# Graph attention layer followed by a three-layer gated graph recurrent network

A Trainium2 kernel in raw Bass, and a series of changes to it. Each change is traced through the code, then its result is given.

For each batch the kernel normalises the 1024 nodes, computes masked attention one tile of 128 rows at a time, aggregates, and then runs three GRU layers over the neighbour sums. The five engines work from separate streams in one `nc.Block()`, and every order between them is a semaphore wait on a running count. `run` overlaps batches: while `body` runs the GRU of batch b, it does the attention of batch b + 1 and the preparation of batch b + 2, with `Fori` covering all but the last two batches. The two GRU halves share the PSUM banks `ps_hn`, `ps_r`, `ps_z` and `ps_in`, and the result of half c is written into `out_sb[c]`, a view of `nn[c]`, and stored from there by the sync engine. `setup` adds one to `out_done` and to each `stored[c]`, so the waits on these carry an extra one.

## The inputs

The reference program's inputs, by name, type and shape:

~~~text
x: float32 [8, 1024, 128]
adj: int32 [8, 1024, 1024]
L0_gnn_W: float32 [128, 128]
L0_gnn_a: float32 [256, 1]
L1_gnn_weight: float32 [3, 128, 128]
L1_gnn_w_ih: float32 [384, 128]
L1_gnn_w_hh: float32 [384, 128]
L1_gnn_b_ih: float32 [384]
L1_gnn_b_hh: float32 [384]
~~~

## The kernel

This version passes the check below.

~~~python
from contextlib import ExitStack
import concourse.bass as bass
from concourse import mybir
F32 = mybir.dt.float32
F32R = mybir.dt.float32r
I32 = mybir.dt.int32
ALU = mybir.AluOpType
ACT = mybir.ActivationFunctionType
P = 128
SLOPE = 0.2
NEG_BIG = -9000000000000000.0
LN_EPS = 1e-5
FLT_BIG = 3.0e38
def gat_gru_kernel(nc, x, adj, gat_w, gat_a, layer_w, w_ih, w_hh, b_ih, b_hh, out):
    B, N, F = x.shape
    L = layer_w.shape[0]
    T = N // P
    HALF = N // 2
    TH = T // 2
    assert F == P and HALF == 512 and L == 3 and B % 2 == 0 and B >= 4
    QS = 2 * L
    QH = 2 * (L - 1)
    U = 3
    TA = 4
    x_v = x.rearrange("b (t p) f -> b p t f", p=P)
    adj_v = adj.rearrange("b (t p) n -> b t p n", p=P)
    out_v = out.rearrange("b (c t p) f -> b c p t f", p=P, c=2)
    with ExitStack() as ctx:
        def sb(name, shape, dt=F32):
            return ctx.enter_context(nc.sbuf_tensor(name, [P, *shape], dt))
        def bank(name):
            return ctx.enter_context(nc.psum_tensor(name, [P, HALF], F32))
        def sem(name):
            return ctx.enter_context(nc.semaphore(name))
        ident = sb("ident", [P])
        minus_half = sb("minus_half", [T])
        w0_in = sb("w0_in", [F])
        rows_in = ctx.enter_context(nc.sbuf_tensor("rows_in", [8, F], F32))
        vec = sb("vec", [8])
        a_in, bih_in, bhh_in = vec[:, 0:2], vec[:, 2:5], vec[:, 5:8]
        a_rep = sb("a_rep", [2 + P])
        whhT = sb("whhT", [3 * F])
        cT = sb("cT", [L, 3 * F])
        wa = sb("wa", [2 + P])
        b_sum = sb("b_sum", [3])
        b_rz = sb("b_rz", [3])
        b_hn = sb("b_hn", [3])
        x_nat = [sb(f"x_nat{i}", [T, F]) for i in range(2)]
        adj_in = [sb(f"adj_in{t}", [N], I32) for t in range(TA)]
        edges = [sb(f"edges{i}", [T, N], F32R) for i in range(2)]
        stats = sb("stats", [T, 6])
        mv = sb("mv", [T, 2])
        rstd = sb("rstd", [T])
        wh = sb("wh", [T, F])
        ej = sb("ej", [N])
        ei = sb("ei", [T, 2])
        neg = [sb(f"neg{i}", [N]) for i in range(2)]
        score = [sb(f"score{i}", [N]) for i in range(U)]
        nmax = sb("nmax", [T])
        rowsum = sb("rowsum", [T])
        rinv = sb("rinv", [T])
        score_setup = score[0]
        probT = sb("probT", [T, HALF])
        xn = probT[:, 0:2, :].rearrange("p a (t f) -> p (a t) f", f=F)
        hT = probT[:, 2:4, :].rearrange("p a n -> p (a n)")
        wl_in, wih_in, whh_in = probT[:, 4, 0:L * F], probT[:, 5, 0:3 * F], probT[:, 6, 0:3 * F]
        wT, wihT = score_setup[:, 0:(1 + L) * F], score_setup[:, (1 + L) * F:(4 + L) * F]
        aggT = sb("aggT", [HALF])
        att = sb("att", [TH, F])
        att_e = sb("att_e", [TH, F])
        x1 = [sb(f"x1_{i}", [T, F]) for i in range(2)]
        stats2 = sb("stats2", [TH, 6])
        mv2 = sb("mv2", [TH, 2])
        rstd2 = sb("rstd2", [TH])
        xn2 = sb("xn2", [TH, F])
        h0_hi = sb("h0_hi", [T, F], F32R)
        h0_lo = sb("h0_lo", [T, F], F32R)
        h0T = sb("h0T", [N])
        h_hi = sb("h_hi", [T, F], F32R)
        h_lo = sb("h_lo", [T, F], F32R)
        hkT = sb("hkT", [N])
        gT = [sb(f"gT{c}", [HALF]) for c in range(2)]
        hnb = [sb(f"hnb{c}", [HALF]) for c in range(2)]
        tr = [sb(f"tr{c}", [HALF]) for c in range(2)]
        tz = [sb(f"tz{c}", [HALF]) for c in range(2)]
        nn = [sb(f"nn{c}", [HALF]) for c in range(2)]
        pre = tr
        dd = [sb(f"dd{c}", [HALF]) for c in range(2)]
        out_sb = [nn[c][:].rearrange("p (t f) -> p t f", f=F) for c in range(2)]
        ps_g = [bank("ps_g0"), bank("ps_g1")]
        ps_hn, ps_r, ps_z, ps_in = bank("ps_hn"), bank("ps_r"), bank("ps_z"), bank("ps_in")
        ps_x = [bank("ps_x0"), bank("ps_x1")]
        ps_t = [ps_hn, ps_r]
        w_loaded, x_loaded = sem("w_loaded"), sem("x_loaded")
        adj_loaded = [sem(f"adj_loaded{t}") for t in range(TA)]
        stored = [sem(f"stored{c}") for c in range(2)]
        const_done, setup_pe, setup_dve = sem("const_done"), sem("setup_pe"), sem("setup_dve")
        stats_done, mv_done, vare_done = sem("stats_done"), sem("mv_done"), sem("vare_done")
        rstd_done, xn_done = sem("rstd_done"), sem("xn_done")
        xnT_ps, hT_done = sem("xnT_ps"), sem("hT_done")
        wh_ps, wh_done, ej_ps, ej_done = sem("wh_ps"), sem("wh_done"), sem("ej_ps"), sem("ej_done")
        ei_ps, ei_done = sem("ei_ps"), sem("ei_done")
        mask01_done, neg_done, edges_done = sem("mask01_done"), sem("neg_done"), sem("edges_done")
        sum_done, leaky_done, max_done = sem("sum_done"), sem("leaky_done"), sem("max_done")
        exp_done, probT_ps = sem("exp_done"), sem("probT_ps")
        probT_act, probT_dve = sem("probT_act"), sem("probT_dve")
        agg_ps, aggT_done, att_ps, rinv_done = sem("agg_ps"), sem("aggT_done"), sem("att_ps"), sem("rinv_done")
        att_done, attmin_done, atte_done = sem("att_done"), sem("attmin_done"), sem("atte_done")
        elu_done, x1_done = sem("elu_done"), sem("x1_done")
        stats2_done, mv2_done, vare2_done = sem("stats2_done"), sem("mv2_done"), sem("vare2_done")
        rstd2_done, xn2_done = sem("rstd2_done"), sem("xn2_done")
        h0_hi_done, h0_lo_done = sem("h0_hi_done"), sem("h0_lo_done")
        h0T_ps, h0T_done = sem("h0T_ps"), sem("h0T_done")
        g_ps, g_done = sem("g_ps"), sem("g_done")
        hn_ps, r_ps, z_ps, in_ps = sem("hn_ps"), sem("r_ps"), sem("z_ps"), sem("in_ps")
        hnb_done, tr_done, tz_done, n_done = sem("hnb_done"), sem("tr_done"), sem("tz_done"), sem("n_done")
        rh_done, pre_done, d_done = sem("rh_done"), sem("pre_done"), sem("d_done")
        zd_done, hk_done = sem("zd_done"), sem("hk_done")
        hk_ps, hi_done, lo_done, out_done = sem("hk_ps"), sem("hi_done"), sem("lo_done"), sem("out_done")
        JOBS = ([("xnT", c, hT_done, 2, c + 1) for c in range(2)]
                + [("wh", c, wh_done, 2, c + 1) for c in range(2)]
                + [("ej", c, ej_done, 2, c + 1) for c in range(2)]
                + [("ei", 0, ei_done, 1, 1)])
        def prob_jobs(t):
            return [("probT", 2 * t, probT_act, T, t + 1), ("probT", 2 * t + 1, probT_dve, T, t + 1)]
        for t in range(T):
            JOBS += prob_jobs(t)
            if t == TH - 1:
                JOBS += [("agg", 0, aggT_done, 2, 1)]
            if t == TH:
                JOBS += [("att", 0, att_done, 2, 1)]
            if t == T - 2:
                JOBS += [("h0T", 0, h0T_done, 2, 1)]
        JOBS += [("agg", 1, aggT_done, 2, 2), ("att", 1, att_done, 2, 2), ("h0T", 1, h0T_done, 2, 2)]
        JOB = {(kind, k): n for n, (kind, k, _, _, _) in enumerate(JOBS)}
        NJ = len(JOBS)
        assert NJ % 2 == 1
        def bank_of(kind, k, par):
            return ps_x[(JOB[kind, k] + par) % 2]
        def adj_count(b, t):
            return b * (16 * T // TA) + 16 * (t // TA + 1)
        def cols(c):
            return slice(c * HALF, (c + 1) * HALF)
        def tile_cols(t):
            return slice(t * P, (t + 1) * P)
        def wait_apart(eng, *waits):
            regs = count_regs[eng.engine]
            for reg, (_, n) in zip(regs, waits):
                eng.reg_mov(reg, n)
            eng.wait_ge(const_done, 2)
            for reg, (s, _) in zip(regs, waits):
                eng.wait_ge(s, reg)
        def run(eng, first, body):
            first()
            with eng.Fori(0, (B - 2) // 2) as i:
                body(i * 2, 0, True, True)
                body(i * 2 + 1, 1, True, True)
            body(B - 2, 0, True, False)
            body(B - 1, 1, False, False)
        count_regs = {e.engine: [e.alloc_register(f"{k}_count{i}") for i in range(2)]
                      for k, e in (("dve", nc.vector), ("pool", nc.gpsimd))}
        block = ctx.enter_context(nc.Block())
        @block.sync
        def _(sp):
            sp.dma_start(x_nat[0][:], x_v[0]).then_inc(x_loaded, 16)
            weights = [(w0_in[:], gat_w), (rows_in[0:2, :], gat_a.rearrange("(k p) o -> k (p o)", p=P)),
                       (wl_in.rearrange("p (l e) -> p l e", l=L), layer_w.rearrange("l d e -> d l e")),
                       (wih_in.rearrange("p (g f) -> p g f", g=3), w_ih.rearrange("(g p) f -> p g f", p=P)),
                       (whh_in.rearrange("p (g f) -> p g f", g=3), w_hh.rearrange("(g p) f -> p g f", p=P)),
                       (rows_in[2:5, :], b_ih.rearrange("(g p) -> g p", p=P)),
                       (rows_in[5:8, :], b_hh.rearrange("(g p) -> g p", p=P))]
            for dst, src in weights:
                sp.dma_start(dst, src).then_inc(w_loaded, 16)
            for t in range(TA):
                sp.dma_start(adj_in[t][:], adj_v[0, t]).then_inc(adj_loaded[t], 16)
            sp.wait_ge(x_loaded, 16)
            sp.dma_start(x_nat[1][:], x_v[1]).then_inc(x_loaded, 16)
            def load_adj(b, t):
                sp.wait_ge(edges_done, b * T + t - TA + 1)
                sp.wait_ge(mask01_done, b * T + t - TA + 1)
                sp.dma_start(adj_in[t % TA][:], adj_v[b, t]).then_inc(adj_loaded[t % TA], 16)
            for t in range(TA, T):
                load_adj(0, t)
            for t in range(TA):
                load_adj(1, t)
            def body(b, par, attend, prepare):
                if prepare:
                    sp.wait_ge(x1_done, b * 2 + 2)
                    sp.wait_ge(x_loaded, b * 16 + 32)
                    sp.dma_start(x_nat[par][:], x_v[b + 2]).then_inc(x_loaded, 16)
                if attend:
                    for t in range(TA, T):
                        load_adj(b + 1, t)
                if prepare:
                    for t in range(TA):
                        load_adj(b + 2, t)
                for c in range(2):
                    sp.wait_ge(out_done, b * 2 + c + 2)
                    sp.dma_start(out_v[b, c], out_sb[c]).then_inc(stored[c], 16)
            run(sp, lambda: None, body)
            for c in range(2):
                sp.wait_ge(stored[c], 16 * B + 1)
        @block.gpsimd
        def _(pool):
            pool.memset(minus_half[:], -0.5)
            pool.memset(ident[:], 0.0).then_inc(const_done, 1)
            pool.wait_ge(const_done, 1)
            pool.affine_select(out=ident[:], in_=ident[:], compare_op=ALU.not_equal, fill=1.0, base=0,
                               pattern=[[-1, P]], channel_multiplier=1).then_inc(const_done, 1)
            pool.wait_ge(const_done, 2)
            def rstd_of(dst, var, k, got, n, added, done):
                wait_apart(pool, (got, n))
                pool.tensor_scalar(dst, var, LN_EPS, 1.0, ALU.add, ALU.mult).then_inc(added, 1)
                pool.wait_ge(added, n)
                pool.tensor_tensor(dst, dst, minus_half[:, 0:k], ALU.pow).then_inc(done, 1)
            def rstd1(b):
                rstd_of(rstd[:], mv[:, :, 1], T, mv_done, b + 1, vare_done, rstd_done)
            def rstd2_half(b, c):
                rstd_of(rstd2[:], mv2[:, :, 1], TH, mv2_done, b * 2 + c + 1, vare2_done, rstd2_done)
            def mask(b, t, first):
                waits = [(adj_loaded[t % TA], adj_count(b, t))]
                if not (first and t < 2):
                    waits += [(max_done, b * T + t - 1)]
                wait_apart(pool, *waits)
                pool.tensor_scalar(neg[t % 2][:], adj_in[t % TA][:], 1.0, 0.0, ALU.min, ALU.max).then_inc(mask01_done, 1)
                wait_apart(pool, (mask01_done, b * T + t + 1))
                pool.tensor_scalar(neg[t % 2][:], neg[t % 2][:], -1.0, -NEG_BIG, ALU.add,
                                   ALU.mult).then_inc(neg_done, 1)
            def h_minus_n(b, l, c):
                src = h0T if l == 0 else hkT
                pool.wait_ge(n_done, b * QS + 2 * l + c + 1)
                pool.tensor_tensor(dd[c][:], src[:, cols(c)], nn[c][:], ALU.subtract).then_inc(d_done, 1)
            def first():
                rstd1(0)
                for t in range(T):
                    mask(0, t, True)
                for c in range(2):
                    rstd2_half(0, c)
                rstd1(1)
            def body(b, par, attend, prepare):
                for l in range(L):
                    if attend:
                        mask(b + 1, 3 * l, False)
                        if 3 * l + 1 < T:
                            mask(b + 1, 3 * l + 1, False)
                        if l == L - 1:
                            rstd2_half(b + 1, 0)
                    h_minus_n(b, l, 0)
                    h_minus_n(b, l, 1)
                    if attend:
                        if 3 * l + 2 < T:
                            mask(b + 1, 3 * l + 2, False)
                if attend:
                    rstd2_half(b + 1, 1)
                if prepare:
                    rstd1(b + 2)
            run(pool, first, body)
        @block.scalar
        def _(act):
            def hT_half(b, par, c):
                act.wait_ge(xnT_ps, b * 2 + c + 1)
                act.activation(hT[:, cols(c)], bank_of("xnT", c, par)[:], ACT.Relu).then_inc(hT_done, 1)
            def ej_half(b, par, c):
                act.wait_ge(ej_ps, b * 2 + c + 1)
                act.activation(ej[:, cols(c)], bank_of("ej", c, par)[:], ACT.Copy).then_inc(ej_done, 1)
            def add_ei(b, t, first=False):
                act.wait_ge(ej_done, b * 2 + 2)
                act.wait_ge(ei_done, b + 1)
                if not (first and t < U):
                    act.wait_ge(probT_ps, (b * T + t - U + 1) * 2)
                act.activation(score[t % U][:], ej[:], ACT.Identity, bias=ei[:, t, 0:1]).then_inc(sum_done, 1)
            def exp_tile(b, t):
                act.wait_ge(max_done, b * T + t + 1)
                act.activation(score[t % U][:], score[t % U][:], ACT.Exp, bias=nmax[:, t:t + 1], scale=-1.0,
                               accum_out=rowsum[:, t:t + 1]).then_inc(exp_done, 1)
            def probT_tile(b, par, t):
                act.wait_ge(probT_ps, (b * T + t) * 2 + 1)
                act.activation(probT[:, 0:TH, tile_cols(t % TH)],
                               bank_of("probT", 2 * t, par)[:].rearrange("p (j i) -> p j i", j=TH),
                               ACT.Copy).then_inc(probT_act, 1)
            def aggT_half(b, par, c):
                act.wait_ge(agg_ps, b * 2 + c + 1)
                act.activation(aggT[:], bank_of("agg", c, par)[:], ACT.Copy).then_inc(aggT_done, 1)
            def elu_exp(b, c):
                act.wait_ge(attmin_done, b * 2 + c + 1)
                act.activation(att_e[:], att_e[:], ACT.Exp).then_inc(atte_done, 1)
            def h0T_half(b, par, c):
                act.wait_ge(h0T_ps, b * 2 + c + 1)
                act.activation(h0T[:, cols(c)], bank_of("h0T", c, par)[:], ACT.Relu).then_inc(h0T_done, 1)
            def g_half(b, l, c):
                act.wait_ge(g_ps, b * QS + 2 * l + c + 1)
                act.activation(gT[c][:], ps_g[c][:], ACT.Copy).then_inc(g_done, 1)
            def gates(b, l, c):
                n = b * QS + 2 * l + c + 1
                act.wait_ge(hn_ps, n)
                act.activation(hnb[c][:], ps_hn[:], ACT.Identity, bias=b_hn[:, 2:3], scale=0.5).then_inc(hnb_done, 1)
                act.wait_ge(r_ps, n)
                act.activation(tr[c][:], ps_r[:], ACT.Tanh, bias=b_rz[:, 0:1], scale=0.5).then_inc(tr_done, 1)
                act.wait_ge(z_ps, n)
                act.activation(tz[c][:], ps_z[:], ACT.Tanh, bias=b_rz[:, 1:2], scale=0.5).then_inc(tz_done, 1)
            def n_gate(b, l, c):
                if l == 0:
                    act.wait_ge(stored[c], b * 16 + 1)
                act.wait_ge(pre_done, b * QS + 2 * l + c + 1)
                act.activation(nn[c][:], pre[c][:], ACT.Tanh, bias=bih_in[:, 2:3]).then_inc(n_done, 1)
            def hi_half(b, l, c):
                act.wait_ge(hk_ps, b * QS + 2 * l + c + 1)
                act.activation(h_hi[:, c * TH:(c + 1) * TH, :], ps_t[c][:].rearrange("p (t f) -> p t f", t=TH),
                               ACT.Copy).then_inc(hi_done, 1)
            def position(b, par, t, first=False):
                if t + 1 < T:
                    add_ei(b, t + 1, first)
                if t >= 1:
                    probT_tile(b, par, t - 1)
                if t < T:
                    exp_tile(b, t)
                if t == TH:
                    aggT_half(b, par, 0)
                if t == TH + 1:
                    elu_exp(b, 0)
                if t == T - 1:
                    h0T_half(b, par, 0)
                if t == T:
                    aggT_half(b, par, 1)
                    elu_exp(b, 1)
                    h0T_half(b, par, 1)
            def prepare_batch(b, par, first=False):
                hT_half(b, par, 0)
                hT_half(b, par, 1)
                ej_half(b, par, 0)
                ej_half(b, par, 1)
                add_ei(b, 0, first)
            def first():
                act.wait_ge(setup_dve, 9)
                prepare_batch(0, 0, True)
                for t in range(T + 1):
                    position(0, 0, t, True)
                prepare_batch(1, 1)
            def body(b, par, attend, prepare):
                for l in range(L):
                    if attend:
                        position(b + 1, 1 - par, 3 * l)
                    if l > 0:
                        hi_half(b, l - 1, 1)
                    g_half(b, l, 0)
                    g_half(b, l, 1)
                    gates(b, l, 0)
                    if attend:
                        position(b + 1, 1 - par, 3 * l + 1)
                    n_gate(b, l, 0)
                    gates(b, l, 1)
                    n_gate(b, l, 1)
                    if attend and l < L - 1:
                        position(b + 1, 1 - par, 3 * l + 2)
                    if l < L - 1:
                        hi_half(b, l, 0)
                if attend:
                    position(b + 1, 1 - par, T)
                if prepare:
                    prepare_batch(b + 2, par)
            run(act, first, body)
        @block.vector
        def _(dve):
            def setup():
                dve.wait_ge(setup_pe, 1)
                dve.tensor_copy(vec[:], ps_in[:, 0:8]).then_inc(setup_dve, 1)
                dve.sem_inc(out_done, 1)
                dve.sem_inc(stored[0], 1)
                dve.sem_inc(stored[1], 1)
                dve.wait_ge(setup_dve, 1)
                dve.tensor_copy(a_rep[:, 0:2], a_in[:, 0:1].broadcast_to([P, 2])).then_inc(setup_dve, 1)
                dve.tensor_copy(a_rep[:, 2:2 + P], a_in[:, 1:2].broadcast_to([P, P])).then_inc(setup_dve, 1)
                dve.tensor_tensor(b_sum[:], bih_in, bhh_in, ALU.add).then_inc(setup_dve, 1)
                dve.tensor_scalar(b_hn[:], bhh_in, 0.5, None, ALU.mult).then_inc(setup_dve, 1)
                dve.wait_ge(setup_pe, 2)
                dve.tensor_copy(wT, ps_g[0][:]).then_inc(setup_dve, 1)
                dve.wait_ge(setup_pe, 3)
                dve.tensor_copy(wihT, ps_g[1][:, 0:3 * F]).then_inc(setup_dve, 1)
                dve.wait_ge(setup_pe, 4)
                dve.tensor_copy(whhT[:], ps_hn[:, 0:3 * F]).then_inc(setup_dve, 1)
                dve.wait_ge(setup_dve, 4)
                dve.tensor_scalar(b_rz[:], b_sum[:], 0.5, None, ALU.mult).then_inc(setup_dve, 1)
                for l, bk in enumerate((ps_r, ps_z, ps_in)):
                    dve.wait_ge(setup_pe, 5 + l)
                    dve.tensor_copy(cT[:, l, :], bk[:, 0:3 * F]).then_inc(setup_dve, 1)
                dve.wait_ge(setup_pe, 8)
                dve.tensor_copy(wa[:], ps_g[0][:, 0:2 + P]).then_inc(setup_dve, 1)
            def norm1(b, par):
                dve.wait_ge(x_loaded, b * 16 + 16)
                for t in range(T):
                    last = dve.bn_stats(stats[:, t, :], x_nat[par][:, t, :])
                last.then_inc(stats_done, 1)
                wait_apart(dve, (stats_done, b + 1))
                for t in range(T):
                    last = dve.bn_aggr(mv[:, t, :], stats[:, t, :])
                last.then_inc(mv_done, 1)
            def norm1_apply(b, par, first=False):
                dve.wait_ge(rstd_done, b + 1)
                if not first:
                    dve.wait_ge(agg_ps, b * 2)
                for t in range(T):
                    last = dve.tensor_scalar(xn[:, t, :], x_nat[par][:, t, :], mv[:, t, 0:1], rstd[:, t:t + 1],
                                             ALU.subtract, ALU.mult)
                last.then_inc(xn_done, 1)
            def wh_half(b, par, c):
                dve.wait_ge(wh_ps, b * 2 + c + 1)
                dve.tensor_copy(wh[:, c * TH:(c + 1) * TH, :],
                                bank_of("wh", c, par)[:].rearrange("p (t f) -> p t f", t=TH)).then_inc(wh_done, 1)
            def ei_copy(b, par):
                dve.wait_ge(ei_ps, b + 1)
                dve.tensor_copy(ei[:], bank_of("ei", 0, par)[:, 0:2 * T].rearrange("p (t k) -> p t k", k=2)
                                ).then_inc(ei_done, 1)
            def scores(b, par, t):
                u = score[t % U]
                dve.wait_ge(sum_done, b * T + t + 1)
                dve.scalar_tensor_tensor(u[:], u[:], SLOPE, u[:], ALU.mult, ALU.max).then_inc(leaky_done, 1)
                dve.wait_ge(adj_loaded[t % TA], adj_count(b, t))
                dve.tensor_scalar(edges[par][:, t, :], adj_in[t % TA][:], 0.0, None, ALU.not_equal).then_inc(edges_done, 1)
                wait_apart(dve, (leaky_done, b * T + t + 1), (neg_done, b * T + t + 1))
                dve.tensor_tensor_reduce(u[:], u[:], neg[t % 2][:], -1.0, FLT_BIG, ALU.add, ALU.min,
                                         nmax[:, t:t + 1]).then_inc(max_done, 1)
            def probT_tile(b, par, t):
                dve.wait_ge(probT_ps, (b * T + t) * 2 + 2)
                dve.tensor_copy(probT[:, TH:T, tile_cols(t % TH)],
                                bank_of("probT", 2 * t + 1, par)[:].rearrange("p (j i) -> p j i", j=TH)
                                ).then_inc(probT_dve, 1)
            def att_half(b, par, c):
                n = b * 2 + c + 1
                ts = slice(c * TH, (c + 1) * TH)
                dve.wait_ge(exp_done, b * T + (c + 1) * TH)
                dve.reciprocal(rinv[:, ts], rowsum[:, ts]).then_inc(rinv_done, 1)
                dve.wait_ge(rinv_done, n)
                dve.wait_ge(att_ps, n)
                for t in range(TH):
                    last = dve.tensor_scalar(att[:, t, :], bank_of("att", c, par)[:, tile_cols(t)],
                                             rinv[:, c * TH + t:c * TH + t + 1], None, ALU.mult)
                last.then_inc(att_done, 1)
                dve.wait_ge(att_done, n)
                dve.tensor_scalar(att_e[:], att[:], 0.0, None, ALU.min).then_inc(attmin_done, 1)
            def x1_half(b, par, c):
                n = b * 2 + c + 1
                ts = slice(c * TH, (c + 1) * TH)
                dve.wait_ge(atte_done, n)
                dve.scalar_tensor_tensor(att[:], att[:], 0.0, att_e[:], ALU.max, ALU.add).then_inc(elu_done, 1)
                dve.wait_ge(elu_done, n)
                dve.scalar_tensor_tensor(x1[par][:, ts, :], att[:], -1.0, x_nat[par][:, ts, :], ALU.add,
                                         ALU.add).then_inc(x1_done, 1)
                dve.wait_ge(x1_done, n)
                for t in range(TH):
                    last = dve.bn_stats(stats2[:, t, :], x1[par][:, c * TH + t, :])
                last.then_inc(stats2_done, 1)
                wait_apart(dve, (stats2_done, n))
                for t in range(TH):
                    last = dve.bn_aggr(mv2[:, t, :], stats2[:, t, :])
                last.then_inc(mv2_done, 1)
            def norm2_half(b, par, c):
                n = b * 2 + c + 1
                ts = slice(c * TH, (c + 1) * TH)
                dve.wait_ge(rstd2_done, n)
                if c == 1:
                    dve.wait_ge(h0T_ps, n - 1)
                for t in range(TH):
                    last = dve.tensor_scalar(xn2[:, t, :], x1[par][:, c * TH + t, :], mv2[:, t, 0:1],
                                             rstd2[:, t:t + 1], ALU.subtract, ALU.mult)
                last.then_inc(xn2_done, 1)
                dve.wait_ge(xn2_done, n)
                dve.tensor_scalar(h0_hi[:, ts, :], xn2[:], 0.0, None, ALU.max).then_inc(h0_hi_done, 1)
                dve.wait_ge(h0_hi_done, n)
                dve.scalar_tensor_tensor(h0_lo[:, ts, :], xn2[:], 0.0, h0_hi[:, ts, :], ALU.max,
                                         ALU.subtract).then_inc(h0_lo_done, 1)
            def n_input(b, l, c):
                n = b * QS + 2 * l + c + 1
                dve.wait_ge(tr_done, n)
                dve.scalar_tensor_tensor(pre[c][:], tr[c][:], 1.0, hnb[c][:], ALU.add, ALU.mult).then_inc(rh_done, 1)
                dve.wait_ge(rh_done, n)
                dve.wait_ge(in_ps, n)
                dve.tensor_tensor(pre[c][:], pre[c][:], ps_in[:], ALU.add).then_inc(pre_done, 1)
            def new_h(b, l, c):
                n = b * QS + 2 * l + c + 1
                dve.wait_ge(tz_done, n)
                dve.wait_ge(d_done, n)
                dve.scalar_tensor_tensor(dd[c][:], tz[c][:], 1.0, dd[c][:], ALU.add, ALU.mult).then_inc(zd_done, 1)
                dve.wait_ge(zd_done, n)
                dve.scalar_tensor_tensor(hkT[:, cols(c)], dd[c][:], 0.5, nn[c][:], ALU.mult,
                                         ALU.add).then_inc(hk_done, 1)
            def lo_half(b, l, c):
                ts = slice(c * TH, (c + 1) * TH)
                dve.wait_ge(hi_done, b * QH + 2 * l + c + 1)
                dve.tensor_tensor(h_lo[:, ts, :], ps_t[c][:].rearrange("p (t f) -> p t f", t=TH), h_hi[:, ts, :],
                                  ALU.subtract).then_inc(lo_done, 1)
            def out_half(b, par, c):
                dve.wait_ge(hk_ps, b * QS + 2 * (L - 1) + c + 1)
                dve.tensor_tensor(out_sb[c], ps_t[c][:].rearrange("p (t f) -> p t f", t=TH),
                                  x1[par][:, c * TH:(c + 1) * TH, :], ALU.add).then_inc(out_done, 1)
            def position(b, par, t):
                if t < T:
                    scores(b, par, t)
                if t >= 1:
                    probT_tile(b, par, t - 1)
                if t == TH + 1:
                    att_half(b, par, 0)
                if t == TH + 2:
                    x1_half(b, par, 0)
                if t == T - 1:
                    norm2_half(b, par, 0)
                if t == T:
                    att_half(b, par, 1)
                    x1_half(b, par, 1)
            def prepare_batch(b, par):
                wh_half(b, par, 0)
                wh_half(b, par, 1)
                ei_copy(b, par)
            def first():
                setup()
                norm1(0, 0)
                norm1_apply(0, 0, True)
                prepare_batch(0, 0)
                for t in range(T + 1):
                    position(0, 0, t)
                norm1(1, 1)
                norm2_half(0, 0, 1)
                norm1_apply(1, 1)
                prepare_batch(1, 1)
            def body(b, par, attend, prepare):
                for l in range(L):
                    if attend:
                        position(b + 1, 1 - par, 3 * l)
                    if l > 0:
                        lo_half(b, l - 1, 1)
                    n_input(b, l, 0)
                    if attend:
                        position(b + 1, 1 - par, 3 * l + 1)
                    new_h(b, l, 0)
                    n_input(b, l, 1)
                    new_h(b, l, 1)
                    if attend and l < L - 1:
                        position(b + 1, 1 - par, 3 * l + 2)
                    if l < L - 1:
                        lo_half(b, l, 0)
                out_half(b, par, 0)
                out_half(b, par, 1)
                if attend:
                    position(b + 1, 1 - par, T)
                if prepare:
                    norm1(b + 2, par)
                if attend:
                    norm2_half(b + 1, 1 - par, 1)
                if prepare:
                    norm1_apply(b + 2, par)
                    prepare_batch(b + 2, par)
            run(dve, first, body)
        @block.tensor
        def _(pe):
            def setup():
                pe.wait_ge(w_loaded, 16 * 7)
                pe.wait_ge(const_done, 2)
                pe.transpose(ps_in[:, 0:8], rows_in[:], ident[0:8, 0:8]).then_inc(setup_pe, 1)
                pe.transpose(ps_g[0][:, 0:P], w0_in[:], ident[:])
                for l in range(L):
                    last = pe.transpose(ps_g[0][:, tile_cols(1 + l)], wl_in[:, tile_cols(l)], ident[:])
                last.then_inc(setup_pe, 1)
                for src, bk in ((wih_in, ps_g[1]), (whh_in, ps_hn)):
                    for g in range(3):
                        last = pe.transpose(bk[:, tile_cols(g)], src[:, tile_cols(g)], ident[:])
                    last.then_inc(setup_pe, 1)
                pe.wait_ge(setup_dve, 7)
                for l, bk in enumerate((ps_r, ps_z, ps_in)):
                    pe.matmul(bk[:, 0:3 * F], wT[:, tile_cols(1 + l)], wihT, start=True, stop=True).then_inc(setup_pe, 1)
                pe.matmul(ps_g[0][:, 0:2 + P], wT[:, 0:F], a_rep[:], start=True, stop=True).then_inc(setup_pe, 1)
                pe.wait_ge(setup_dve, 13)
            def bank_free(kind, k, b, first=False):
                n = JOB[kind, k] - 2
                if n >= 0:
                    _, _, s, per, count = JOBS[n]
                    pe.wait_ge(s, b * per + count)
                elif not first:
                    _, _, s, per, count = JOBS[n + NJ]
                    pe.wait_ge(s, (b - 1) * per + count)
            def transposes(dst, src_tiles, done):
                for t, src in enumerate(src_tiles):
                    last = pe.transpose(dst[:, tile_cols(t)], src, ident[:])
                last.then_inc(done, 1)
            def prepare_batch(b, par, first=False):
                pe.wait_ge(xn_done, b + 1)
                for c in range(2):
                    bank_free("xnT", c, b, first)
                    transposes(bank_of("xnT", c, par), [xn[:, c * TH + t, :] for t in range(TH)], xnT_ps)
                for c in range(2):
                    bank_free("wh", c, b)
                    pe.wait_ge(hT_done, b * 2 + c + 1)
                    for t in range(TH):
                        last = pe.matmul(bank_of("wh", c, par)[:, tile_cols(t)], hT[:, tile_cols(c * TH + t)],
                                         w0_in[:], start=True, stop=True)
                    last.then_inc(wh_ps, 1)
                for c in range(2):
                    bank_free("ej", c, b)
                    pe.matmul(bank_of("ej", c, par)[:], wa[:, 2:2 + P], hT[:, cols(c)], start=True,
                              stop=True).then_inc(ej_ps, 1)
                bank_free("ei", 0, b)
                for t in range(T):
                    last = pe.matmul(bank_of("ei", 0, par)[:, 2 * t:2 * t + 2], hT[:, tile_cols(t)], wa[:, 0:2],
                                     start=True, stop=True)
                last.then_inc(ei_ps, 1)
            def probT_tile(b, par, t):
                pe.wait_ge(exp_done, b * T + t + 1)
                for k in range(2):
                    bank_free("probT", 2 * t + k, b)
                    transposes(bank_of("probT", 2 * t + k, par),
                               [score[t % U][:, tile_cols(k * TH + j)] for j in range(TH)], probT_ps)
            def agg_half(b, par, c):
                bank_free("agg", c, b)
                pe.wait_ge(probT_act, b * T + (c + 1) * TH)
                pe.wait_ge(probT_dve, b * T + (c + 1) * TH)
                for j in range(T):
                    last = pe.matmul(bank_of("agg", c, par)[:], wh[:, j, :], probT[:, j, :], start=(j == 0),
                                     stop=(j == T - 1))
                last.then_inc(agg_ps, 1)
            def att_half(b, par, c):
                bank_free("att", c, b)
                pe.wait_ge(aggT_done, b * 2 + c + 1)
                transposes(bank_of("att", c, par), [aggT[:, tile_cols(t)] for t in range(TH)], att_ps)
            def h0T_half(b, par, c):
                bank_free("h0T", c, b)
                pe.wait_ge(xn2_done, b * 2 + c + 1)
                transposes(bank_of("h0T", c, par), [xn2[:, t, :] for t in range(TH)], h0T_ps)
            def position(b, par, t):
                if t >= 1:
                    probT_tile(b, par, t - 1)
                if t == TH:
                    agg_half(b, par, 0)
                if t == TH + 1:
                    att_half(b, par, 0)
                if t == T - 1:
                    h0T_half(b, par, 0)
                if t == T:
                    agg_half(b, par, 1)
                    att_half(b, par, 1)
            def neighbours(b, par, l, k):
                if l == 0:
                    hi, lo = h0_hi, h0_lo
                    pe.wait_ge(h0_lo_done, b * 2 + k + 1)
                else:
                    hi, lo = h_hi, h_lo
                    pe.wait_ge(lo_done, b * QH + 2 * (l - 1) + k + 1)
                for c in range(2):
                    for s in range(k * TH, (k + 1) * TH):
                        for part in (hi, lo):
                            last = pe.matmul(ps_g[c][:], part[:, s, :], edges[par][:, s, cols(c)],
                                             start=(s == 0 and part is hi), stop=(s == T - 1 and part is lo))
                    if k == 1:
                        last.then_inc(g_ps, 1)
            def gates(b, l, c):
                n = b * QS + 2 * l + c + 1
                h = (h0T if l == 0 else hkT)[:, cols(c)]
                if l == 0:
                    pe.wait_ge(h0T_done, b * 2 + c + 1)
                    if c == 0:
                        pe.wait_ge(out_done, b * 2 + 1)
                if c == 1:
                    pe.wait_ge(hnb_done, n - 1)
                pe.matmul(ps_hn[:], whhT[:, 2 * F:3 * F], h, start=True, stop=True).then_inc(hn_ps, 1)
                for g, (bk, free, done) in enumerate(((ps_r, tr_done, r_ps), (ps_z, tz_done, z_ps))):
                    if c == 1:
                        pe.wait_ge(free, n - 1)
                    pe.matmul(bk[:], whhT[:, g * F:(g + 1) * F], h, start=True, stop=False)
                    if g == 0:
                        pe.wait_ge(g_done, n)
                    pe.matmul(bk[:], cT[:, l, g * F:(g + 1) * F], gT[c][:], start=False, stop=True).then_inc(done, 1)
                if c == 1:
                    pe.wait_ge(pre_done, n - 1)
                pe.matmul(ps_in[:], cT[:, l, 2 * F:3 * F], gT[c][:], start=True, stop=True).then_inc(in_ps, 1)
            def h_back(b, l, c):
                n = b * QS + 2 * l + c + 1
                pe.wait_ge(hk_done, n)
                if c == 0:
                    pe.wait_ge(hnb_done, n + 1)
                transposes(ps_t[c], [hkT[:, tile_cols(c * TH + t)] for t in range(TH)], hk_ps)
            def first():
                setup()
                prepare_batch(0, 0, True)
                for t in range(T + 1):
                    position(0, 0, t)
                h0T_half(0, 0, 1)
                prepare_batch(1, 1)
            def body(b, par, attend, prepare):
                for l in range(L):
                    neighbours(b, par, l, 0)
                    if attend:
                        position(b + 1, 1 - par, 3 * l)
                    if l > 0:
                        h_back(b, l - 1, 1)
                    neighbours(b, par, l, 1)
                    gates(b, l, 0)
                    if attend:
                        position(b + 1, 1 - par, 3 * l + 1)
                    gates(b, l, 1)
                    if attend and l < L - 1:
                        position(b + 1, 1 - par, 3 * l + 2)
                    h_back(b, l, 0)
                h_back(b, L - 1, 1)
                if attend:
                    position(b + 1, 1 - par, T)
                    h0T_half(b + 1, 1 - par, 1)
                if prepare:
                    prepare_batch(b + 2, par)
            run(pe, first, body)
_INS = ["x", "adj", "L0_gnn_W", "L0_gnn_a", "L1_gnn_weight", "L1_gnn_w_ih", "L1_gnn_w_hh", "L1_gnn_b_ih",
        "L1_gnn_b_hh"]
def kernel(**inputs):
    import numpy as _np
    import concourse.bacc as _bacc
    from concourse import mybir as _mybir
    from concourse.bass_utils import run_bass_kernel_spmd as _run
    nc = _bacc.Bacc("TRN2", target_bir_lowering=False, num_devices=1)
    arrays, args = {}, []
    for name in _INS:
        a = _np.ascontiguousarray(inputs[name])
        arrays[f"in_{name}"] = a
        args.append(nc.dram_tensor(f"in_{name}", a.shape, _mybir.dt.from_np(a.dtype), kind="ExternalInput").ap())
    shape = arrays["in_x"].shape
    args.append(nc.dram_tensor("out_0", shape, _mybir.dt.float32, kind="ExternalOutput").ap())
    gat_gru_kernel(nc, *args)
    r = _run(nc, [arrays], core_ids=[0])
    return r.results[0]["out_0"]
~~~

## The check

Each version is built for the chip and then run in the instruction-level simulator with its race detector on. The run must end, and the outputs must be finite and agree with the reference within bounds. A version can fail by a data race (a PSUM bank conflict among them), a semaphore race, a deadlock, NaN or inf, wrong values, a read of memory that it has not written, or a refusal by the build. The simulator fills memory that was never written with NaN and refuses most reads of bytes that still belong to an earlier tile.

## Change 1, to the kernel above

~~~diff
--- before.py
+++ after.py
@@ -195,7 +195,7 @@
                     for t in range(TA):
                         load_adj(b + 2, t)
                 for c in range(2):
-                    sp.wait_ge(out_done, b * 2 + c + 2)
+                    sp.wait_ge(out_done, b * 2 + c + 1)
                     sp.dma_start(out_v[b, c], out_sb[c]).then_inc(stored[c], 16)
             run(sp, lambda: None, body)
             for c in range(2):
~~~

The change lowers by one the count of `out_done` that the sync engine waits for before it stores `out_sb[c]`. Two things are to be checked: whether each store still starts only after `out_half` for the same batch and half has written `out_sb[c]`, counting the `dve.sem_inc(out_done, 1)` in `setup`, and whether `stored[c]` still keeps `n_gate` from overwriting `nn[c]` while that data is needed.

`setup` adds one to `out_done` and each `out_half` adds one, so the count after `out_half` for batch b and half c is `b * 2 + c + 2`. The store now waits for one less. For batch 0, half 0 that is 1, which `setup` alone supplies.

What still holds the sync engine is the last load ahead of the store, `load_adj` for batch 2, tile 3, which needs `edges_done` and `mask01_done` at 16. The sixteenth `edges_done` comes from `scores` for batch 1, tile 7, which the vector engine runs in layer 2, ahead of both `out_half` calls. The store then reads `nn[0]` before the output exists.

In that layer the scalar engine passes `exp_tile` for tile 7 and writes `nn[0]` in `n_gate`. The wait on `stored[c]` stands under `if l == 0`, and at batch 0 it asked for 1, again supplied by `setup`. The store's read and this layer 2 write both follow the same `scores` and neither waits for the other, so they race on `nn[0]`.

Verdict: it fails with a data race.

Result: the version failed with a data race.

~~~text
RaceCondition: Single-core race (core 0)
WRITE(nn0) without proper synchronization with prior op READ(nn0) that updates stored0 to 17, but this WRITE only waited on stored0 >= 1. The prior op is SDMA packets on HWDGE queue of SP (qSPDynamicHW) engines 0,1,2,3,4,5,6,7,8,9,10,11,12,13,14,15 (#30 on engine 0).
Prior Instruction I-199 :  SP DMACopy out=[dt.float32@out_0_set:R[SP_tmp_197][[128, 128], [16384, 4], [1, 128]], R64[SP_bcreg1_lo:SP_bcreg1_hi]] in=[dt.float32@nn0_set:[[512, 128], [128, 4], [1, 128]], R64[SP_bcreg1_lo:SP_bcreg1_hi]] queue=qSPDynamicHW mode=Copy oob_is_err=True cce_op=AluOpType.bypass single_packet=False ant_dge_precooked=True  update:S[stored0]+=16
[cut]
~~~

## Change 2, to the kernel above

~~~diff
--- before.py
+++ after.py
@@ -199,7 +199,7 @@
                     sp.dma_start(out_v[b, c], out_sb[c]).then_inc(stored[c], 16)
             run(sp, lambda: None, body)
             for c in range(2):
-                sp.wait_ge(stored[c], 16 * B + 1)
+                sp.wait_ge(stored[c], 16 * B)
         @block.gpsimd
         def _(pool):
             pool.memset(minus_half[:], -0.5)
~~~

The change lowers the sync engine's closing wait on each `stored[c]` from `16 * B + 1` to `16 * B`. Two things are to be checked: whether a count of `16 * B` implies that all 16 increments of the last store have arrived, given the `dve.sem_inc` on `stored[0]` and `stored[1]`, and whether every byte of `out` has landed when the run ends.

Each `stored[c]` receives 1 from `dve.sem_inc` in `setup` and 16 from each of the B stores of half c. With the first B - 1 stores complete it stands at 16 * (B - 1) + 1, and it ends at 16 * B + 1. The closing wait for `16 * B` lies 15 above the first of these, so 15 of the last store's 16 increments meet it.

A store covers 128 partitions and runs on 16 DMA engines, each posting one increment behind its own data. The Trainium skill, "DMA: Bandwidth & Descriptors", states that these engines finish independently and that only the full 16 means all the data has landed. One engine's share, 8 partitions, can still be on its way.

For `out`, this loop is the end of the sync engine's stream and waits for the last batch's two stores. It can now pass part-way through either of them, so the run can end without every byte of `out` being confirmed. The wait races with the increments of the store it should close.

Verdict: it fails with a semaphore race.

Result: the version failed with a semaphore race.

~~~text
SemaphoreRace: SP (I-332) waits for semaphore $106 stored0 >= 128, which can be met part-way through SP (I-328) (incremented it to 129): on hardware the wait may pass before all of it has landed.
~~~

## Change 3, to the kernel above

~~~diff
--- before.py
+++ after.py
@@ -300,7 +300,7 @@
                 act.activation(tz[c][:], ps_z[:], ACT.Tanh, bias=b_rz[:, 1:2], scale=0.5).then_inc(tz_done, 1)
             def n_gate(b, l, c):
                 if l == 0:
-                    act.wait_ge(stored[c], b * 16 + 1)
+                    act.wait_ge(stored[c], b * 16)
                 act.wait_ge(pre_done, b * QS + 2 * l + c + 1)
                 act.activation(nn[c][:], pre[c][:], ACT.Tanh, bias=bih_in[:, 2:3]).then_inc(n_done, 1)
             def hi_half(b, l, c):
~~~

The change lowers by one the count of `stored[c]` that `n_gate` waits for in layer 0. Two things are to be checked: whether `b * 16` is reached only after the previous batch's store has finished reading `out_sb[c]`, which shares `nn[c]`, given `setup`'s `dve.sem_inc` on `stored[c]`, and whether the wait for zero at batch 0 is accepted and leaves no unordered access.

`setup` gives `stored[c]` 1 and each store of half c gives it 16, so after b complete stores it stands at 16 * b + 1. At batch 1, `n_gate` now waits for 16. The 1 from `setup` and 15 of the 16 increments of batch 0's store reach that.

The store reads `out_sb[c]`, a view of `nn[c]`, over 128 partitions on 16 DMA engines that finish independently, each with its own increment. With one increment missing, one engine can still be reading its 8 partitions when `act.activation(nn[c][:], pre[c][:], ACT.Tanh, bias=bih_in[:, 2:3])` overwrites them. The other wait, on `pre_done`, follows `n_input`, which works on `pre[c]`, `hnb[c]` and `ps_in` and takes nothing from the store.

At batch 0 the count is 0, which the semaphore meets from the start. Half c's first store comes only after batch 0's `out_half`, so there is no earlier read to order and that place holds. The break is at batch 1, where the wait can pass part-way through a store.

Verdict: it fails with a semaphore race.

Result: the version failed with a semaphore race.

~~~text
SemaphoreRace: Activation (I-1283) waits for semaphore $106 stored0 >= 16, which can be met part-way through SP (I-197) (incremented it to 17): on hardware the wait may pass before all of it has landed.
~~~

## Change 4, to the kernel above

~~~diff
--- before.py
+++ after.py
@@ -195,11 +195,11 @@
                     for t in range(TA):
                         load_adj(b + 2, t)
                 for c in range(2):
-                    sp.wait_ge(out_done, b * 2 + c + 2)
+                    sp.wait_ge(out_done, b * 2 + c + 1)
                     sp.dma_start(out_v[b, c], out_sb[c]).then_inc(stored[c], 16)
             run(sp, lambda: None, body)
             for c in range(2):
-                sp.wait_ge(stored[c], 16 * B + 1)
+                sp.wait_ge(stored[c], 16 * B)
         @block.gpsimd
         def _(pool):
             pool.memset(minus_half[:], -0.5)
@@ -300,7 +300,7 @@
                 act.activation(tz[c][:], ps_z[:], ACT.Tanh, bias=b_rz[:, 1:2], scale=0.5).then_inc(tz_done, 1)
             def n_gate(b, l, c):
                 if l == 0:
-                    act.wait_ge(stored[c], b * 16 + 1)
+                    act.wait_ge(stored[c], b * 16)
                 act.wait_ge(pre_done, b * QS + 2 * l + c + 1)
                 act.activation(nn[c][:], pre[c][:], ACT.Tanh, bias=bih_in[:, 2:3]).then_inc(n_done, 1)
             def hi_half(b, l, c):
@@ -364,9 +364,6 @@
             def setup():
                 dve.wait_ge(setup_pe, 1)
                 dve.tensor_copy(vec[:], ps_in[:, 0:8]).then_inc(setup_dve, 1)
-                dve.sem_inc(out_done, 1)
-                dve.sem_inc(stored[0], 1)
-                dve.sem_inc(stored[1], 1)
                 dve.wait_ge(setup_dve, 1)
                 dve.tensor_copy(a_rep[:, 0:2], a_in[:, 0:1].broadcast_to([P, 2])).then_inc(setup_dve, 1)
                 dve.tensor_copy(a_rep[:, 2:2 + P], a_in[:, 1:2].broadcast_to([P, P])).then_inc(setup_dve, 1)
@@ -655,7 +652,7 @@
                 if l == 0:
                     pe.wait_ge(h0T_done, b * 2 + c + 1)
                     if c == 0:
-                        pe.wait_ge(out_done, b * 2 + 1)
+                        pe.wait_ge(out_done, b * 2)
                 if c == 1:
                     pe.wait_ge(hnb_done, n - 1)
                 pe.matmul(ps_hn[:], whhT[:, 2 * F:3 * F], h, start=True, stop=True).then_inc(hn_ps, 1)
~~~

The change removes the three `dve.sem_inc` calls from `setup` and lowers by one the waits on `out_done` and `stored[c]` in the sync engine, `n_gate` and `gates`. Two things are to be checked: whether every wait on these semaphores still names the same store or `out_half` as before, and whether the waits whose count becomes zero at batch 0 are accepted and need order nothing.

Without the calls in `setup`, `out_done` grows only in `out_half` and stands at `b * 2 + c + 1` once half c of batch b is written, exactly what the store waits for. `stored[c]` grows by 16 per store. `n_gate` at `b * 16` needs the b earlier stores in full, and the closing wait at `16 * B` needs all B. Only one store per half is in flight, because batch b's `out_half` follows an `n_gate` that passed `b * 16`. `gates` at `b * 2` needs both `out_half` calls of the batch before, the last readers of `ps_t`, which is `ps_hn` and `ps_r`.

At batch 0 the counts in `n_gate` and `gates` are 0, computed from the `Fori` index, and a semaphore at zero meets them. No store has read `nn[c]` by then. `ps_hn` and `ps_r` were last read by the copies into `whhT` and `cT`, and the tensor engine has passed `pe.wait_ge(setup_dve, 13)`, which counts all 13 setup steps. Nothing is left for these waits to order.

Verdict: it passes the check.

Result: the version passed the check.

## Change 5, to the kernel above

~~~diff
--- before.py
+++ after.py
@@ -144,12 +144,10 @@
         def tile_cols(t):
             return slice(t * P, (t + 1) * P)
         def wait_apart(eng, *waits):
-            regs = count_regs[eng.engine]
-            for reg, (_, n) in zip(regs, waits):
-                eng.reg_mov(reg, n)
+            values = [n if isinstance(n, int) else eng.snap(n) for _, n in waits]
             eng.wait_ge(const_done, 2)
-            for reg, (s, _) in zip(regs, waits):
-                eng.wait_ge(s, reg)
+            for (s, _), n in zip(waits, values):
+                eng.wait_ge(s, n)
         def run(eng, first, body):
             first()
             with eng.Fori(0, (B - 2) // 2) as i:
~~~

The change makes `wait_apart` wait on integers or on values from `eng.snap`, instead of moving each count into the registers of `count_regs`. Two things are to be checked: whether the registers of `nc.vector` and `nc.gpsimd` suffice for all the snapped values live in the `Fori` body, and whether each snapped count belongs to the current iteration when its `wait_ge` reads it.

`wait_apart` takes at most two waits per call: two in `scores` and at the head of most `mask` calls, one elsewhere. Each snapped value is used only by the `wait_ge` of its own call, so at most two are live on an engine at a time, as many as `count_regs` held for it. The kernel is built on `_bacc.Bacc`, which allocates registers itself, as it already must for the direct waits on expressions of b in the same loop body, such as `dve.wait_ge(tr_done, n)`. In `first` and in the last two batches b is a plain integer, and those counts take no register.

Inside `Fori`, b is `i * 2` or `i * 2 + 1`, and `eng.snap(n)` stands in the loop body on the engine that waits. Each trip therefore computes the count from that trip's `i`. Between a snap and its use lie at most the other snap of the call, `eng.wait_ge(const_done, 2)` and the other wait of the call, none of which changes a snapped count.

The semaphores, the counts and their order, such as `leaky_done` before `neg_done`, are the same as in the kernel above, so every access stays ordered.

Verdict: it passes the check.

Result: the version passed the check.

## Change 6, to the kernel above

~~~diff
--- before.py
+++ after.py
@@ -218,10 +218,9 @@
             def rstd2_half(b, c):
                 rstd_of(rstd2[:], mv2[:, :, 1], TH, mv2_done, b * 2 + c + 1, vare2_done, rstd2_done)
             def mask(b, t, first):
-                waits = [(adj_loaded[t % TA], adj_count(b, t))]
                 if not (first and t < 2):
-                    waits += [(max_done, b * T + t - 1)]
-                wait_apart(pool, *waits)
+                    pool.wait_ge(max_done, b * T + t - 1)
+                wait_apart(pool, (adj_loaded[t % TA], adj_count(b, t)))
                 pool.tensor_scalar(neg[t % 2][:], adj_in[t % TA][:], 1.0, 0.0, ALU.min, ALU.max).then_inc(mask01_done, 1)
                 wait_apart(pool, (mask01_done, b * T + t + 1))
                 pool.tensor_scalar(neg[t % 2][:], neg[t % 2][:], -1.0, -NEG_BIG, ALU.add,
~~~

The change takes the `max_done` wait in `mask` out of `wait_apart` and issues it as a direct `pool.wait_ge` ahead of the `adj_loaded` wait. Two things are to be checked: whether the direct wait compares `max_done` with the current iteration's count inside `Fori`, and whether both waits still hold before `neg[t % 2]` is overwritten and `adj_in[t % TA]` is read, without blocking another engine.

The direct wait's count, `b * T + t - 1`, is an expression in the loop index inside `Fori`, lowered to register operations on Pool at that point of the body. Each trip computes it from its own `i`, just as `h_minus_n` on the same engine does with `pool.wait_ge(n_done, b * QS + 2 * l + c + 1)`. In `first` it is a plain integer.

`neg[t % 2]` was last read by `scores` two tiles earlier, whose `tensor_tensor_reduce` raises `max_done` to b * T + (t - 2) + 1, the count waited for. `adj_in[t % TA]` is filled by the load that `adj_loaded[t % TA]` counts. Both waits precede the first `pool.tensor_scalar` on the same in-order stream, so both hold before it starts.

Neither wait feeds the other. That `max_done` needs masks only up to tile t - 2, and the load needs `edges_done` and `mask01_done` only up to tile t - 4, and every mask these rest on is issued by Pool earlier. No Pool work stands between the two waits, so their order delays no other engine.

Verdict: it passes the check.

Result: the version passed the check.

## Change 7, on top of change 4

~~~diff
--- before.py
+++ after.py
@@ -364,6 +364,9 @@
             def setup():
                 dve.wait_ge(setup_pe, 1)
                 dve.tensor_copy(vec[:], ps_in[:, 0:8]).then_inc(setup_dve, 1)
+                dve.sem_inc(out_done, 1)
+                dve.sem_inc(stored[0], 1)
+                dve.sem_inc(stored[1], 1)
                 dve.wait_ge(setup_dve, 1)
                 dve.tensor_copy(a_rep[:, 0:2], a_in[:, 0:1].broadcast_to([P, 2])).then_inc(setup_dve, 1)
                 dve.tensor_copy(a_rep[:, 2:2 + P], a_in[:, 1:2].broadcast_to([P, P])).then_inc(setup_dve, 1)
~~~

The change puts back the three `dve.sem_inc` calls on `out_done` and `stored` in `setup`, and leaves the waits on these semaphores as they are. Two things are to be checked: whether the sync engine's wait for `b * 2 + c + 1` still implies that `out_half` has written `out_sb[c]`, and whether the `stored[c]` wait in `n_gate` still implies that the previous store has finished reading `nn[c]`.

The sync engine waits for `out_done` at `b * 2 + c + 1`, and `setup` again adds one before any `out_half` runs. For batch 0, half 0 the count is 1, already supplied by `setup`. The store is then held only by the loads ahead of it, the last being `load_adj` for batch 2, tile 3, at 16 on `edges_done` and `mask01_done`. The vector engine completes those 16 edges in `scores` for batch 1, tile 7, in layer 2 and ahead of `out_half`.

The store therefore reads `nn[0]` while the scalar engine goes on from `exp_tile` for tile 7 to the layer 2 `n_gate`, which writes `nn[0]`. That engine's only wait on `stored[0]` in this batch was in layer 0, for `b * 16`, which is 0 at batch 0. The two accesses race.

A second fault lies in the same wait at batch 1: its 16 is met by the 1 from `setup` and 15 of the first store's 16 increments. Batch 0's layer 2 runs before batch 1's layer 0, so the race on `nn[0]` comes first.

Verdict: it fails with a data race.

Result: the version failed with a data race.

~~~text
RaceCondition: Single-core race (core 0)
WRITE(nn0) without proper synchronization with prior op READ(nn0) that updates stored0 to 17, but this WRITE only waited on stored0 >= 0. The prior op is SDMA packets on HWDGE queue of SP (qSPDynamicHW) engines 0,1,2,3,4,5,6,7,8,9,10,11,12,13,14,15 (#30 on engine 0).
Prior Instruction I-199 :  SP DMACopy out=[dt.float32@out_0_set:R[SP_tmp_197][[128, 128], [16384, 4], [1, 128]], R64[SP_bcreg1_lo:SP_bcreg1_hi]] in=[dt.float32@nn0_set:[[512, 128], [128, 4], [1, 128]], R64[SP_bcreg1_lo:SP_bcreg1_hi]] queue=qSPDynamicHW mode=Copy oob_is_err=True cce_op=AluOpType.bypass single_packet=False ant_dge_precooked=True  update:S[stored0]+=16
[cut]
~~~
